# Embedding gathers, three-layer compressed interaction network, and an MLP head

A Trainium2 kernel in raw Bass, and a series of changes to it. Each change is traced through the code, then its result is given.

The kernel gathers 39 embedding fields for 2048 rows, lays them out in DRAM as `x0_rows`, and works through 64 chunks of 32 rows. Each chunk runs three interaction stages in the order stage 1 of c, stage 0 of c + 1, stage 2 of c, in groups of up to two tiles. VectorE makes each group's products; WHOLE groups go straight to TensorE, while split groups are first rounded into `high` by ScalarE and get their remainder in `low` from GpSimd or VectorE. ScalarE's `layer_out` applies bias and ReLU to the `z` banks and feeds the next stage, and VectorE sums the outputs over D in `sum_direct` and `sum_last`. Explicit semaphores with computed counts order everything, and an MLP over the collected features ends the kernel.

## The inputs

The reference program's inputs, by name, type and shape:

~~~text
dense_ctx: float32 [2048, 16]
ids: int32 [2048, 39]
tbl_0: float32 [1250, 16]
tbl_1: float32 [1250, 16]
tbl_2: float32 [12500, 16]
tbl_3: float32 [1250, 16]
tbl_4: float32 [125000, 16]
tbl_5: float32 [1000, 16]
tbl_6: float32 [1250, 16]
tbl_7: float32 [1250, 16]
tbl_8: float32 [125000, 16]
tbl_9: float32 [1250, 16]
tbl_10: float32 [1250, 16]
tbl_11: float32 [1250, 16]
tbl_12: float32 [1000, 16]
tbl_13: float32 [1250, 16]
tbl_14: float32 [1250, 16]
tbl_15: float32 [12500, 16]
tbl_16: float32 [1000, 16]
tbl_17: float32 [12500, 16]
tbl_18: float32 [1250, 16]
tbl_19: float32 [12500, 16]
tbl_20: float32 [1250, 16]
tbl_21: float32 [1250, 16]
tbl_22: float32 [12500, 16]
tbl_23: float32 [1250, 16]
tbl_24: float32 [12500, 16]
tbl_25: float32 [125000, 16]
tbl_26: float32 [12500, 16]
tbl_27: float32 [125000, 16]
tbl_28: float32 [125000, 16]
tbl_29: float32 [1000, 16]
tbl_30: float32 [12500, 16]
tbl_31: float32 [1250, 16]
tbl_32: float32 [1000, 16]
tbl_33: float32 [1250, 16]
tbl_34: float32 [125000, 16]
tbl_35: float32 [12500, 16]
tbl_36: float32 [1000, 16]
tbl_37: float32 [1250, 16]
tbl_38: float32 [1250, 16]
W_top1: float32 [272, 512]
b_top1: float32 [512]
W_top2: float32 [512, 256]
b_top2: float32 [256]
W_top3: float32 [256, 1]
L0_rec_w0: float32 [39, 39, 128]
L0_rec_w1: float32 [39, 64, 128]
L0_rec_w2: float32 [39, 64, 128]
L0_rec_b0: float32 [128]
L0_rec_b1: float32 [128]
L0_rec_b2: float32 [128]
~~~

## The kernel

This version passes the check below.

~~~python
from contextlib import ExitStack
import concourse.bass as bass
import concourse.mybir as mybir
import numpy as np
B, F, D = 2048, 39, 16
S, H = 128, 64
N = B * D
CB = 32
CN = CB * D
CHUNKS = B // CB
GB = 128
GATHERS = B // GB
PER_GATHER = GB // CB
SHIFTS = (F + 1) // 2
JT = 3
T0 = -(-SHIFTS // JT)
LAST0 = (SHIFTS - JT * (T0 - 1)) * F
XROWS = F + SHIFTS - 1
TK = -(-F // 2)
PAIR = 2
WHOLE, BY_POOL, BY_DVE = "whole", "low parts by GpSimd", "low parts by VectorE"
KINDS = {
    0: [BY_POOL, BY_DVE, BY_POOL, WHOLE],
    1: [WHOLE, BY_POOL, BY_DVE, BY_POOL, WHOLE, BY_POOL, WHOLE, BY_DVE, BY_POOL, WHOLE],
}
KINDS[2] = KINDS[1]
WHOLE_SLOTS, POOL_SLOTS, SPLIT_SLOTS = 3, 2, 5
AFTER, OUT2, XA, OUT0 = 9, 5, 2, 5
T1, T2 = 512, 256
CTX = 16
MB = 512
STAGED = {0: 0, 1: T0, 2: T0 + TK}
TURNED = T0 + 2 * TK
ALL_TILES = TURNED + T0
class Group:
    def __init__(self, stage, chunk, g, counts):
        total = T0 if stage == 0 else TK
        self.stage, self.chunk, self.g, self.kind = stage, chunk, g, KINDS[stage][g]
        self.tiles = range(PAIR * g, min(PAIR * (g + 1), total))
        self.ends_layer = self.tiles[-1] == total - 1
        self.rows = 128 if stage else (LAST0 if self.ends_layer else JT * F)
        self.split = self.kind != WHOLE
        self.n = counts["all"]
        self.k = counts["split"]
        self.of_kind = counts[self.kind]
        counts["all"] += 1
        counts["split"] += self.split
        counts[self.kind] += 1
        self.slot = self.of_kind % {WHOLE: WHOLE_SLOTS, BY_POOL: POOL_SLOTS, BY_DVE: 1}[self.kind]
        self.split_slot = self.k % SPLIT_SLOTS
def plan():
    counts = dict.fromkeys(("all", "split", WHOLE, BY_POOL, BY_DVE), 0)
    order = [(0, 0)]
    for c in range(CHUNKS):
        order += [(1, c)] + [(0, c + 1)] * (c + 1 < CHUNKS) + [(2, c)]
    return {(stage, c): [Group(stage, c, g, counts) for g in range(len(KINDS[stage]))]
            for stage, c in order}
PLAN = plan()
EVERY = [g for gs in PLAN.values() for g in gs]
SPLITS = [g for g in EVERY if g.split]
WHOLES = [g for g in EVERY if not g.split]
LIKE = 2
PER = {"all": sum(map(len, KINDS.values())),
       "split": sum(k != WHOLE for ks in KINDS.values() for k in ks),
       BY_POOL: sum(k == BY_POOL for ks in KINDS.values() for k in ks),
       BY_DVE: sum(k == BY_DVE for ks in KINDS.values() for k in ks)}
assert (PER["all"] - PER["split"]) % WHOLE_SLOTS == 0
assert PER[BY_POOL] % POOL_SLOTS == 0 and PER["split"] % SPLIT_SLOTS == 0
WHOLE_TILE, SPLIT_TILE = {}, {}
for _stage in range(3):
    for _group in PLAN[_stage, 0]:
        for _t in _group.tiles:
            _to = SPLIT_TILE if _group.split else WHOLE_TILE
            _to[_stage, _t] = len(_to)
def tower(nc, tables, ids, ctx_t, staged, wt1, wt1c, wt2, cols, out):
    f32, f32r, i32 = mybir.dt.float32, mybir.dt.float32r, mybir.dt.int32
    ALU, ACT, AX = mybir.AluOpType, mybir.ActivationFunctionType, mybir.AxisListType
    x0_dram = nc.dram_tensor("x0_rows", (XROWS, N), f32, kind="Internal").ap()
    feats_dram = nc.dram_tensor("feats_all", (128, 2, B), f32, kind="Internal").ap()
    with ExitStack() as stack:
        def sb(name, shape, dt=f32):
            return stack.enter_context(nc.sbuf_tensor(name, shape, dt))
        def bank(name, banks=1):
            return stack.enter_context(nc.psum_tensor(name, [128, banks * 512], f32))
        def sem(name):
            return stack.enter_context(nc.semaphore(name))
        w_whole = sb("w_whole", [128, len(WHOLE_TILE), S])
        w_high = sb("w_high", [128, len(SPLIT_TILE), S], f32r)
        w_low = sb("w_low", [128, len(SPLIT_TILE), S], f32r)
        cols_sb = sb("cols_sb", [128, 3 + T1 // 128 + 2 * (T2 // 128)])
        bias = [cols_sb[:, i:i + 1] for i in range(3)]
        bt1 = [cols_sb[:, 3 + i:4 + i] for i in range(4)]
        bt2 = [cols_sb[:, 7 + i:8 + i] for i in range(2)]
        wt3 = [cols_sb[:, 9 + i:10 + i] for i in range(2)]
        ids_sb = [sb(f"ids{i}", [GB, F], i32) for i in range(2)]
        rows_sb = [sb(f"rows{i}", [GB, F * D]) for i in range(2)]
        xh = [sb(f"xh{i}", [128, TK, CN]) for i in range(2)]
        xa = sb("xa", [JT * F, CN])
        xb = sb("xb", [JT * F, T0, CN])
        prod_whole = sb("prod_whole", [128, WHOLE_SLOTS, PAIR, CN])
        prod_pool = sb("prod_pool", [128, POOL_SLOTS, PAIR, CN])
        high = sb("high", [128, SPLIT_SLOTS, PAIR, CN], f32r)
        low = sb("low", [128, SPLIT_SLOTS, PAIR, CN], f32r)
        direct = sb("direct", [128, CN])
        last = sb("last", [128, CN])
        chunk_feats = [sb(f"chunk_feats{i}", [128, 2, CB]) for i in range(2)]
        stage_sb = xh[1][:, :, :].rearrange("p t n -> p (t n)")[:, 0:ALL_TILES * S].rearrange(
            "p (t s) -> p t s", s=S)
        flat = xh[0][:, :, :].rearrange("p t n -> p (t n)")
        n1, n2 = T1 // 128, T2 // 128
        wt1_sb = flat[:, 0:2 * T1].rearrange("p (i n) -> p i n", n=T1)
        wt2_sb = flat[:, 1024:1024 + n1 * T2].rearrange("p (i n) -> p i n", n=T2)
        wt1c_sb = flat[0:CTX, 2048:2048 + T1]
        ctx_sb = flat[0:CTX, 2560:2560 + B]
        feats = flat[:, 4608:4608 + 2 * B].rearrange("p (i b) -> p i b", b=B)
        h1 = xh[1][:, 0:n1, :]
        h2 = xh[1][:, n1:n1 + n2, :]
        y_sb = xh[1][0:1, 8:8 + B // MB, :]
        z = [bank(f"z{i}") for i in range(3)]
        xk = [bank("x1"), bank("x2")]
        xa_ps = bank("xa_ps")
        prod_dve = bank("prod_dve", PAIR)
        prod_dve_v = prod_dve[:, :].rearrange("p (i n) -> p i n", n=CN)
        mlp = [prod_dve[:, 0:512], prod_dve[:, 512:1024], xa_ps[:, :]]
        staged_loaded = sem("staged_loaded")
        cols_loaded = sem("cols_loaded")
        mlp_loaded = sem("mlp_loaded")
        w0_summed = sem("w0_summed")
        w_rounded = sem("w_rounded")
        w_ready = sem("w_ready")
        pads_cleared = sem("pads_cleared")
        ids_loaded = [sem(f"ids_loaded{i}") for i in range(2)]
        gather_begun = sem("gather_begun")
        gathered = [sem(f"gathered{i}") for i in range(2)]
        stored = [sem(f"stored{i}") for i in range(2)]
        xh_loaded = [sem(f"xh_loaded{i}") for i in range(2)]
        x0_loaded = sem("x0_loaded")
        xa_copied = sem("xa_copied")
        products_ready = sem("products_ready")
        high_ready = sem("high_ready")
        low_by_pool = sem("low_by_pool")
        low_by_dve = sem("low_by_dve")
        products_used = sem("products_used")
        relu_done = [sem(f"relu{i}_done") for i in range(3)]
        direct_summed = sem("direct_summed")
        feats_stored = [sem(f"feats_stored{i}") for i in range(2)]
        feats_loaded = [sem(f"feats_loaded{i}") for i in range(B // MB)]
        last_summed = sem("last_summed")
        hidden1_done = sem("hidden1_done")
        hidden1_relu = sem("hidden1_relu")
        hidden2_done = sem("hidden2_done")
        hidden2_relu = sem("hidden2_relu")
        y_done = sem("y_done")
        y_copied = sem("y_copied")
        y_stored = sem("y_stored")
        def groups(stage, c):
            return PLAN[stage, c if isinstance(c, int) else LIKE + (stage == 0)]
        def count(c, group, value, per):
            if isinstance(c, int):
                return value
            return (c - group.chunk) * PER[per] + value
        def wait_count(engine, semaphore, c, group, value, per):
            if value > 0:
                engine.wait_ge(semaphore, count(c, group, value, per))
        def wait_made(engine, stage, c):
            group = groups(stage, c)[-1]
            wait_count(engine, products_ready, c, group, group.n + 1, "all")
        def over_chunks(engine, step):
            step(0, 0)
            step(1, 1)
            with engine.Fori(1, CHUNKS // 2 - 1) as i:
                step(2 * i, 0)
                step(2 * i + 1, 1)
            step(CHUNKS - 2, 0)
            step(CHUNKS - 1, 1)
        block = stack.enter_context(nc.Block())
        @block.sync
        def _(sp):
            def load_ids(t, p):
                sp.dma_start(ids_sb[p][:, :], ids[bass.ds(t * GB, GB), :]).then_inc(ids_loaded[p], 16)
            def store_rows(t, p, uses):
                sp.wait_ge(gathered[p], uses * F * 16)
                src = rows_sb[p][:, :].rearrange("b (f d) -> b f d", d=D)
                dst = x0_dram.rearrange("f (b d) -> b f d", d=D)[bass.ds(t * GB, GB), :, :]
                sp.dma_start(dst[:, 0:F, :], src).then_inc(stored[p], 16)
                sp.dma_start(dst[:, F:XROWS, :], src[:, 0:XROWS - F, :]).then_inc(stored[p], 16)
            def load_pairs(c):
                col = x0_dram[:, bass.ds(c * CN, CN)]
                for jj in range(JT):
                    n = (SHIFTS - jj + JT - 1) // JT
                    at = slice(jj * F, (jj + 1) * F)
                    sp.dma_start(xa[at, :], col[0:F, :]).then_inc(x0_loaded, 16)
                    step = col.ap[0][0]
                    shifted = bass.AP(tensor=col.tensor, offset=col.offset + jj * step,
                                      ap=[[step, F], [JT * step, n], [1, CN]])
                    sp.dma_start(xb[at, 0:n, :], shifted).then_inc(x0_loaded, 16)
            def load_fields(c, p):
                col = x0_dram[:, bass.ds(c * CN, CN)]
                step = col.ap[0][0]
                for hh in range(2):
                    n = (F + 1 - hh) // 2
                    spread = bass.AP(tensor=col.tensor, offset=col.offset + hh * step,
                                     ap=[[0, H], [2 * step, n], [1, CN]])
                    sp.dma_start(xh[p][hh * H:(hh + 1) * H, 0:n, :], spread).then_inc(xh_loaded[p], 16)
            def store_feats(c, p):
                sp.wait_ge(direct_summed, c + 1)
                sp.wait_ge(last_summed, c + 1)
                sp.dma_start(feats_dram[:, :, bass.ds(c * CB, CB)],
                             chunk_feats[p][:, :, :]).then_inc(feats_stored[p], 16)
            def block_of_chunks(t, p, uses, first=False, next_ids=True, next_rows=True):
                sp.wait_ge(stored[p], uses * 32)
                for q in range(PER_GATHER):
                    c = PER_GATHER * t + q
                    if not (first and q == 0):
                        wait_made(sp, 0, c - 1)
                    load_pairs(c)
                    if not (first and q < 2):
                        wait_made(sp, 2, c - 2)
                    elif q == 1:
                        sp.wait_ge(pads_cleared, 2)
                    load_fields(c, q % 2)
                    if not (first and q < 3):
                        store_feats(c - 3, (q + 1) % 2)
                    if q == 0 and next_ids:
                        sp.wait_ge(gathered[p], uses * F * 16)
                        load_ids(t + 2, p)
                if next_rows:
                    store_rows(t + 1, 1 - p, uses if p == 0 else uses + 1)
            load_ids(0, 0)
            load_ids(1, 1)
            sp.dma_start(stage_sb, staged).then_inc(staged_loaded, 16)
            sp.dma_start(cols_sb[:, :], cols).then_inc(cols_loaded, 16)
            store_rows(0, 0, 1)
            block_of_chunks(0, 0, 1, first=True)
            block_of_chunks(1, 1, 1)
            with sp.Fori(1, GATHERS // 2 - 1) as i:
                block_of_chunks(2 * i, 0, i + 1)
                block_of_chunks(2 * i + 1, 1, i + 1)
            block_of_chunks(GATHERS - 2, 0, GATHERS // 2, next_ids=False)
            block_of_chunks(GATHERS - 1, 1, GATHERS // 2, next_ids=False, next_rows=False)
            wait_made(sp, 2, CHUNKS - 2)
            for dst, src in ((wt1_sb, wt1), (wt2_sb, wt2), (wt1c_sb, wt1c), (ctx_sb, ctx_t)):
                sp.dma_start(dst, src).then_inc(mlp_loaded, 16)
            for c in range(CHUNKS - 3, CHUNKS):
                store_feats(c, c % 2)
            for p in range(2):
                sp.wait_ge(feats_stored[p], 16 * CHUNKS // 2)
            for m in range(B // MB):
                at = slice(m * MB, (m + 1) * MB)
                sp.dma_start(feats[:, :, at], feats_dram[:, :, at]).then_inc(feats_loaded[m], 16)
            sp.wait_ge(y_copied, B // MB)
            sp.dma_start(out.rearrange("(m b) o -> o m b", b=MB), y_sb).then_inc(y_stored, 16)
            sp.wait_ge(y_stored, 16)
        @block.gpsimd
        def _(pool):
            def begin_gather(p, uses, first=False):
                pool.wait_ge(ids_loaded[p], uses * 16)
                if not first:
                    pool.wait_ge(stored[p], (uses - 1) * 32)
                pool.sem_inc(gather_begun, 1)
            def gather(p, f):
                pool.indirect_dma_start(
                    rows_sb[p][:, f * D:(f + 1) * D], None, tables[f],
                    bass.IndirectOffsetOnAxis(ap=ids_sb[p][:, f:f + 1], axis=0),
                ).then_inc(gathered[p], 16)
            def chunk(c, p=None, fields=()):
                fields = list(fields)
                stages = [(1, c), (0, c + 1), (2, c)]
                if isinstance(c, int) and c == CHUNKS - 1:
                    stages.pop(1)
                mine = [(g, at) for s, at in stages for g in groups(s, at) if g.kind == BY_POOL]
                for i, (g, at) in enumerate(mine):
                    low_parts(g, at)
                    share = -(-len(fields) // (len(mine) - i))
                    for _ in range(share):
                        gather(p, fields.pop(0))
            def low_parts(g, c):
                wait_count(pool, high_ready, c, g, g.k + 1, "split")
                n = len(g.tiles)
                pool.tensor_tensor(
                    low[0:g.rows, g.split_slot, 0:n, :], prod_pool[0:g.rows, g.slot, 0:n, :],
                    high[0:g.rows, g.split_slot, 0:n, :].bitcast(f32), ALU.subtract,
                ).then_inc(low_by_pool, 1)
            pool.memset(xh[0][H:128, TK - 1, :], 0.0).then_inc(pads_cleared, 1)
            begin_gather(0, 1, True)
            for f in range(F):
                gather(0, f)
            pool.wait_ge(w_ready, 1)
            pool.memset(xh[1][H:128, TK - 1, :], 0.0).then_inc(pads_cleared, 1)
            pool.wait_ge(pads_cleared, 2)
            begin_gather(1, 1, True)
            for g in groups(0, 0):
                if g.kind == BY_POOL:
                    low_parts(g, 0)
            half = (F + 1) // 2
            chunk(0, 1, range(half))
            chunk(1, 1, range(half, F))
            quarters = [range(F * q // PER_GATHER, F * (q + 1) // PER_GATHER) for q in range(PER_GATHER)]
            with pool.Fori(0, GATHERS // 2 - 1) as i:
                for p in range(2):
                    begin_gather(p, i + 2)
                    for q in range(PER_GATHER):
                        chunk(i * (2 * PER_GATHER) + (2 + PER_GATHER * p + q), p, quarters[q])
            for c in range(2 + PER_GATHER * (GATHERS - 2), CHUNKS):
                chunk(c)
        @block.vector
        def _(dve):
            def low_parts(g, c):
                wait_count(dve, high_ready, c, g, g.k + 1, "split")
                n = len(g.tiles)
                dve.tensor_tensor(
                    low[0:g.rows, g.split_slot, 0:n, :], prod_dve_v[0:g.rows, 0:n, :],
                    high[0:g.rows, g.split_slot, 0:n, :].bitcast(f32), ALU.subtract,
                ).then_inc(low_by_dve, 1)
            def products(stage, c, spread, shared, after=None):
                owed = None
                for g in groups(stage, c):
                    if g.kind == WHOLE:
                        into = prod_whole[:, g.slot, :, :]
                        if g.of_kind >= WHOLE_SLOTS:
                            wait_count(dve, products_used, c, g,
                                       WHOLES[g.of_kind - WHOLE_SLOTS].n + 1, "all")
                    elif g.kind == BY_POOL:
                        into = prod_pool[:, g.slot, :, :]
                        wait_count(dve, low_by_pool, c, g, g.of_kind - POOL_SLOTS + 1, BY_POOL)
                    else:
                        into = prod_dve_v
                        wait_count(dve, low_by_dve, c, g, g.of_kind, BY_DVE)
                    n = len(g.tiles)
                    t = slice(g.tiles[0], g.tiles[0] + n)
                    dve.tensor_tensor(
                        into[0:g.rows, 0:n, :], spread[0:g.rows, t, :],
                        shared[0:g.rows, :].unsqueeze(1).broadcast_to([g.rows, n, CN]), ALU.mult,
                    ).then_inc(products_ready, 1)
                    if owed:
                        low_parts(owed, c)
                    owed = g if g.kind == BY_DVE else None
                    if g.g == AFTER + 0 and after:
                        after()
                assert not owed
            def sum_over_d(into, src, done):
                dve.tensor_reduce(into, src[:, :].rearrange("p (b d) -> p b d", d=D),
                                  axis=AX.X, op=ALU.add).then_inc(done, 1)
            def sum_last(c, p):
                dve.wait_ge(relu_done[2], c + 1)
                sum_over_d(chunk_feats[p][:, 1, :], last, last_summed)
            def sum_direct(c, p):
                dve.wait_ge(relu_done[1], 3 * c + 3)
                if not isinstance(c, int) or c >= 2:
                    dve.wait_ge(feats_stored[p], 8 * (c - p))
                sum_over_d(chunk_feats[p][:, 0, :], direct, direct_summed)
            def layer0(c):
                dve.wait_ge(x0_loaded, (c + 1) * 2 * JT * 16)
                dve.wait_ge(xa_copied, c + 1)
                products(0, c, xb, xa_ps)
            def chunk(c, p):
                dve.wait_ge(xh_loaded[p], 16 * (c - p) + 32)
                dve.wait_ge(relu_done[0], 3 * c + 2)
                begun = isinstance(c, int) and c == 0
                products(1, c, xh[p], xk[0], None if begun else lambda: sum_last(c - 1, 1 - p))
                if not (isinstance(c, int) and c == CHUNKS - 1):
                    layer0(c + 1)
                dve.wait_ge(relu_done[1], 3 * c + 2)
                products(2, c, xh[p], xk[1], lambda: sum_direct(c, p))
            dve.wait_ge(staged_loaded, 16)
            dve.tensor_tensor(stage_sb[:, 0:T0, :], stage_sb[:, 0:T0, :],
                              stage_sb[:, TURNED:TURNED + T0, :], ALU.add).then_inc(w0_summed, 1)
            dve.wait_ge(w0_summed, 1)
            firsts = [g for stage in range(3) for g in PLAN[stage, 0]]
            def weight_tiles(g):
                n = len(g.tiles)
                to = (SPLIT_TILE if g.split else WHOLE_TILE)[g.stage, g.tiles[0]]
                at = STAGED[g.stage] + g.tiles[0]
                return slice(to, to + n), stage_sb[:, at:at + n, :]
            for g in firsts:
                to, src = weight_tiles(g)
                dve.tensor_copy((w_high if g.split else w_whole)[:, to, :], src).then_inc(w_rounded, 1)
            dve.wait_ge(w_rounded, len(firsts))
            for g in firsts:
                if g.split:
                    to, src = weight_tiles(g)
                    last_low = dve.tensor_tensor(w_low[:, to, :], src, w_high[:, to, :].bitcast(f32),
                                                 ALU.subtract)
            last_low.then_inc(w_ready, 1)
            dve.wait_ge(pads_cleared, 1)
            layer0(0)
            over_chunks(dve, chunk)
            sum_last(CHUNKS - 1, 1)
            for m in range(B // MB):
                dve.wait_ge(y_done, m + 1)
                dve.tensor_copy(y_sb[:, m, :], mlp[2][0:1, :]).then_inc(y_copied, 1)
        @block.tensor
        def _(pe):
            def contract(stage, c):
                if not (isinstance(c, int) and c == 0):
                    pe.wait_ge(relu_done[stage], (1 if stage == 2 else 3) * c)
                for g in groups(stage, c):
                    def mm(weights, table, src, i, is_last=False):
                        t = g.tiles[i]
                        return pe.matmul(
                            z[stage][:, :], weights[0:g.rows, table[stage, t], :],
                            src[0:g.rows, i, :], start=t == 0 and weights is not w_low and src is not lows,
                            stop=g.ends_layer and is_last)
                    every = range(len(g.tiles))
                    lows = None
                    if g.kind == WHOLE:
                        wait_count(pe, products_ready, c, g, g.n + 1, "all")
                        src = prod_whole[:, g.slot, :, :]
                        for i in every:
                            done = mm(w_whole, WHOLE_TILE, src, i, i == every[-1])
                    else:
                        wait_count(pe, high_ready, c, g, g.k + 1, "split")
                        highs = high[:, g.split_slot, :, :]
                        lows = low[:, g.split_slot, :, :]
                        for i in every:
                            mm(w_high, SPLIT_TILE, highs, i)
                            mm(w_low, SPLIT_TILE, highs, i)
                        made = low_by_pool if g.kind == BY_POOL else low_by_dve
                        wait_count(pe, made, c, g, g.of_kind + 1, g.kind)
                        for i in every:
                            done = mm(w_high, SPLIT_TILE, lows, i, i == every[-1])
                    done.then_inc(products_used, 1)
            def chunk(c, p):
                contract(1, c)
                if not (isinstance(c, int) and c == CHUNKS - 1):
                    contract(0, c + 1)
                contract(2, c)
            pe.wait_ge(w_ready, 1)
            contract(0, 0)
            over_chunks(pe, chunk)
            pe.wait_ge(mlp_loaded, 64)
            pe.wait_ge(cols_loaded, 16)
            for m in range(B // MB):
                at = slice(m * MB, (m + 1) * MB)
                pe.wait_ge(feats_loaded[m], 16)
                for j in range(n1):
                    k = n1 * m + j
                    if k >= 2:
                        pe.wait_ge(hidden1_relu, k - 1)
                    if m and j < 2:
                        pe.wait_ge(hidden2_relu, n2 * m - 1 + j)
                    js = slice(j * 128, (j + 1) * 128)
                    acc = mlp[k % 2]
                    pe.matmul(acc, wt1_sb[:, 0, js], feats[:, 0, at], start=True, stop=False)
                    pe.matmul(acc, wt1_sb[:, 1, js], feats[:, 1, at], start=False, stop=False)
                    pe.matmul(acc, wt1c_sb[:, js], ctx_sb[:, at], start=False,
                              stop=True).then_inc(hidden1_done, 1)
                pe.wait_ge(hidden1_relu, n1 * (m + 1))
                for j in range(n2):
                    js = slice(j * 128, (j + 1) * 128)
                    for i in range(n1):
                        mm = pe.matmul(mlp[j], wt2_sb[:, i, js], h1[:, i, :],
                                       start=i == 0, stop=i == n1 - 1)
                    mm.then_inc(hidden2_done, 1)
                pe.wait_ge(hidden2_relu, n2 * (m + 1))
                if m:
                    pe.wait_ge(y_copied, m)
                for i in range(n2):
                    mm = pe.matmul(mlp[2][0:1, :], wt3[i], h2[:, i, :], start=i == 0, stop=i == n2 - 1)
                mm.then_inc(y_done, 1)
        @block.scalar
        def _(act):
            def layer_out(stage, c):
                end = groups(stage, c)[-1]
                wait_count(act, products_used, c, end, end.n + 1, "all")
                begun = isinstance(c, int) and c == 0
                if stage == 2:
                    if not begun:
                        act.wait_ge(last_summed, c)
                    act.activation(last[:, :], z[2][:, :], ACT.Relu,
                                   bias=bias[2]).then_inc(relu_done[2], 1)
                    return
                if not begun:
                    wait_made(act, stage + 1, c - 1)
                feed = slice(0, H) if stage == 0 else slice(H, 128)
                leave = slice(H, 128) if stage == 0 else slice(0, H)
                for half in (slice(0, H), slice(H, 128)):
                    act.activation(xk[stage][half, :], z[stage][feed, :], ACT.Relu,
                                   bias=bias[stage][feed, :]).then_inc(relu_done[stage], 1)
                if stage == 0 and not begun:
                    act.wait_ge(direct_summed, c)
                act.activation(direct[leave, :], z[stage][leave, :], ACT.Relu,
                               bias=bias[stage][leave, :]).then_inc(relu_done[stage], 1)
            def copy_xa(c):
                act.wait_ge(x0_loaded, (c + 1) * 2 * JT * 16)
                if not (isinstance(c, int) and c == 0):
                    wait_made(act, 0, c - 1)
                act.activation(xa_ps[0:JT * F, :], xa[:, :], ACT.Copy).then_inc(xa_copied, 1)
            def round_group(g, c):
                wait_count(act, products_ready, c, g, g.n + 1, "all")
                if g.k >= SPLIT_SLOTS:
                    wait_count(act, products_used, c, g, SPLITS[g.k - SPLIT_SLOTS].n + 1, "all")
                n = len(g.tiles)
                src = prod_pool[:, g.slot, :, :] if g.kind == BY_POOL else prod_dve_v
                act.activation(high[0:g.rows, g.split_slot, 0:n, :], src[0:g.rows, 0:n, :],
                               ACT.Copy).then_inc(high_ready, 1)
            def round_stage(stage, c, between=()):
                between = dict(between)
                for i, g in enumerate(g for g in groups(stage, c) if g.split):
                    round_group(g, c)
                    if i in between:
                        between[i]()
            def chunk(c, p):
                final = isinstance(c, int) and c == CHUNKS - 1
                begun = isinstance(c, int) and c == 0
                during1 = {}
                if not begun:
                    during1[OUT2] = lambda: layer_out(2, c - 1)
                if not final:
                    during1[XA] = lambda: copy_xa(c + 1)
                round_stage(1, c, during1)
                if not final:
                    round_stage(0, c + 1)
                layer_out(1, c)
                round_stage(2, c, {} if final else {OUT0: lambda: layer_out(0, c + 1)})
            act.wait_ge(cols_loaded, 16)
            copy_xa(0)
            round_stage(0, 0)
            layer_out(0, 0)
            over_chunks(act, chunk)
            layer_out(2, CHUNKS - 1)
            for m in range(B // MB):
                for j in range(n1):
                    k = n1 * m + j
                    act.wait_ge(hidden1_done, k + 1)
                    if m and j == 0:
                        act.wait_ge(hidden2_done, n2 * m)
                    act.activation(h1[:, j, :], mlp[k % 2], ACT.Relu,
                                   bias=bt1[j]).then_inc(hidden1_relu, 1)
                for j in range(n2):
                    act.wait_ge(hidden2_done, n2 * m + j + 1)
                    if m and j == 0:
                        act.wait_ge(y_done, m)
                    act.activation(h2[:, j, :], mlp[j], ACT.Relu,
                                   bias=bt2[j]).then_inc(hidden2_relu, 1)
def kernel(**inputs):
    import concourse.bacc as bacc
    from concourse.bass_utils import run_bass_kernel_spmd
    a = {k: np.ascontiguousarray(np.asarray(v)) for k, v in inputs.items()}
    w0 = a["L0_rec_w0"]
    w0a = np.zeros((128, T0, S), w0.dtype)
    w0b = np.zeros((128, T0, S), w0.dtype)
    first = np.arange(F)
    for j in range(SHIFTS):
        second = (first + j) % F
        at = slice(j % JT * F, (j % JT + 1) * F)
        w0a[at, j // JT] = w0[first, second]
        if j:
            w0b[at, j // JT] = w0[second, first]
    def by_fields(w):
        tiles = np.zeros((2 * TK, H, w.shape[2]), w.dtype)
        tiles[:F] = w
        return np.ascontiguousarray(tiles.reshape(TK, 2 * H, w.shape[2]).transpose(1, 0, 2))
    def by_128(m):
        return np.ascontiguousarray(m.reshape(-1, 128, m.shape[1]).transpose(1, 0, 2))
    turned = np.r_[H:S, 0:H]
    wt1 = a["W_top1"]
    cols = np.concatenate(
        [a["L0_rec_b0"].reshape(1, S), a["L0_rec_b1"][turned].reshape(1, S),
         a["L0_rec_b2"].reshape(1, S), a["b_top1"].reshape(-1, 128), a["b_top2"].reshape(-1, 128),
         a["W_top3"].reshape(-1, 128)]).T
    arrays = {
        "ids": a["ids"],
        "ctx_t": np.ascontiguousarray(a["dense_ctx"].T),
        "staged": np.concatenate([w0a, by_fields(a["L0_rec_w1"][:, :, turned]),
                                  by_fields(a["L0_rec_w2"]), w0b], axis=1),
        "wt1": by_128(np.concatenate([wt1[H:2 * H], wt1[0:H], wt1[2 * H:4 * H]])),
        "wt1c": np.ascontiguousarray(wt1[4 * H:]),
        "wt2": by_128(a["W_top2"]),
        "cols": np.ascontiguousarray(cols),
    }
    names = list(arrays)
    for f in range(F):
        arrays[f"tbl_{f}"] = a[f"tbl_{f}"]
    nc = bacc.Bacc("TRN2", target_bir_lowering=False, num_devices=1)
    dram = {k: nc.dram_tensor(k, v.shape, mybir.dt.from_np(v.dtype), kind="ExternalInput").ap()
            for k, v in arrays.items()}
    out = nc.dram_tensor("out", (B, 1), mybir.dt.float32, kind="ExternalOutput").ap()
    tower(nc, [dram[f"tbl_{f}"] for f in range(F)], *[dram[k] for k in names], out)
    r = run_bass_kernel_spmd(nc, [arrays], core_ids=[0])
    return r.results[0]["out"]
~~~

## The check

Each version is built for the chip and then run in the instruction-level simulator with its race detector on. The run must end, and the outputs must be finite and agree with the reference within bounds. A version can fail by a data race (a PSUM bank conflict among them), a semaphore race, a deadlock, NaN or inf, wrong values, a read of memory that it has not written, or a refusal by the build. The simulator fills memory that was never written with NaN and refuses most reads of bytes that still belong to an earlier tile.

## Change 1, to the kernel above

~~~diff
--- before.py
+++ after.py
@@ -25,7 +25,7 @@
 }
 KINDS[2] = KINDS[1]
 WHOLE_SLOTS, POOL_SLOTS, SPLIT_SLOTS = 3, 2, 5
-AFTER, OUT2, XA, OUT0 = 9, 5, 2, 5
+AFTER, OUT2, XA, OUT0 = 5, 3, 2, 3
 T1, T2 = 512, 256
 CTX = 16
 MB = 512
@@ -335,7 +335,7 @@
                     if owed:
                         low_parts(owed, c)
                     owed = g if g.kind == BY_DVE else None
-                    if g.g == AFTER + 0 and after:
+                    if g.g == AFTER and after:
                         after()
                 assert not owed
             def sum_over_d(into, src, done):
@@ -505,14 +505,14 @@
                 begun = isinstance(c, int) and c == 0
                 during1 = {}
                 if not begun:
-                    during1[OUT2] = lambda: layer_out(2, c - 1)
+                    during1[1] = lambda: layer_out(2, c - 1)
                 if not final:
-                    during1[XA] = lambda: copy_xa(c + 1)
+                    during1[2] = lambda: copy_xa(c + 1)
                 round_stage(1, c, during1)
                 if not final:
                     round_stage(0, c + 1)
                 layer_out(1, c)
-                round_stage(2, c, {} if final else {OUT0: lambda: layer_out(0, c + 1)})
+                round_stage(2, c, {} if final else {1: lambda: layer_out(0, c + 1)})
             act.wait_ge(cols_loaded, 16)
             copy_xa(0)
             round_stage(0, 0)
~~~

The change moves VectorE's sums to after group 5 and hard-codes ScalarE's points: earlier ones for its two `layer_out` calls, the same one for `copy_xa`. Two things are to be checked: whether VectorE can reach `sum_direct(c)` while ScalarE waits for `direct_summed` in `layer_out(0, c + 1)`, and whether `relu_done[2]` reaches the count `sum_last(c - 1)` awaits without needing later products of that stage.

In stage 2 ScalarE rounds groups 1 and 2, then `layer_out(0, c + 1)` waits for `direct_summed` c + 1. VectorE must get through group 5 first. Group 3 waits for the low part of stage 0's group 2, group 5 for that of stage 2's group 1, and `low_parts` of group 2 for its `high_ready`: all are rounded by then. Group 4 waits for the use of stage 1's group 9, which `layer_out(1, c)` awaited too. That call also gave `relu_done[1]` 3c + 3. The `feats_stored` count comes from storing chunk c - 2, which waits on products and sums already made. `sum_direct(c)` is reachable.

In stage 1 `layer_out(2, c - 1)` follows split index 1, group 2, while `sum_last(c - 1)` follows group 5. ScalarE therefore needs no product past group 2. Its own waits are for the use of stage 2's group 9 of chunk c - 1, whose products and roundings are complete, and `last_summed` c - 1, from `sum_last(c - 2)`. `relu_done[2]` reaches c.

Verdict: it passes the check.

Result: the version passed the check.

## Change 2, to the kernel above

~~~diff
--- before.py
+++ after.py
@@ -24,8 +24,8 @@
     1: [WHOLE, BY_POOL, BY_DVE, BY_POOL, WHOLE, BY_POOL, WHOLE, BY_DVE, BY_POOL, WHOLE],
 }
 KINDS[2] = KINDS[1]
-WHOLE_SLOTS, POOL_SLOTS, SPLIT_SLOTS = 3, 2, 5
-AFTER, OUT2, XA, OUT0 = 9, 5, 2, 5
+WHOLE_SLOTS, POOL_SLOTS, SPLIT_SLOTS = 3, 5, 3
+AFTER, OUT2, XA, OUT0 = 5, 3, 2, 3
 T1, T2 = 512, 256
 CTX = 16
 MB = 512
~~~

The change gives `prod_pool` five slots and `high` and `low` three, and moves the sums and the `layer_out` calls earlier. Two things are to be checked: whether `round_group` can always obtain the `products_used` count for its reused `high` slot without a circular wait, and whether `layer_out(2, c - 1)` needs only products that VectorE makes before `sum_last(c - 1)`.

A chunk has 15 split groups and 10 BY_POOL groups, so 3 and 5 slots divide evenly. `round_group` of split k waits for TensorE's use of split k - 3. In stage 1, groups 1, 2, 3 wait on stage 2's groups 5, 7, 8 of chunk c - 1, and groups 5, 7, 8 on stage 1's 1, 2, 3. VectorE's low part of group 2 follows group 3's product and needs only group 2's `high`. Stage 0's three wait on stage 1's 5, 7, 8, stage 2's first three on stage 0's, and its last three on its own first three. TensorE enters the stages on `relu_done` counts from `layer_out(1, c - 1)`, `layer_out(0, c)` and `layer_out(2, c - 1)`, each earlier on ScalarE than a rounding that depends on it. Every wait points backwards.

`OUT2` 3 puts `layer_out(2, c - 1)` after group 5's rounding, and `AFTER` 5 puts `sum_last(c - 1)` after group 5's product. To get there VectorE needs group 2's `high` and the low part of stage 2's group 3, five BY_POOL groups back. No later product is needed. In stage 2, `OUT0` 3 and `sum_direct(c)` meet at group 5 likewise: its product precedes both.

Verdict: it passes the check.

Result: the version passed the check.

## Change 3, on top of change 1

~~~diff
--- before.py
+++ after.py
@@ -76,7 +76,6 @@
     f32, f32r, i32 = mybir.dt.float32, mybir.dt.float32r, mybir.dt.int32
     ALU, ACT, AX = mybir.AluOpType, mybir.ActivationFunctionType, mybir.AxisListType
     x0_dram = nc.dram_tensor("x0_rows", (XROWS, N), f32, kind="Internal").ap()
-    feats_dram = nc.dram_tensor("feats_all", (128, 2, B), f32, kind="Internal").ap()
     with ExitStack() as stack:
         def sb(name, shape, dt=f32):
             return stack.enter_context(nc.sbuf_tensor(name, shape, dt))
@@ -103,7 +102,7 @@
         low = sb("low", [128, SPLIT_SLOTS, PAIR, CN], f32r)
         direct = sb("direct", [128, CN])
         last = sb("last", [128, CN])
-        chunk_feats = [sb(f"chunk_feats{i}", [128, 2, CB]) for i in range(2)]
+        feats = sb("feats", [128, 2, B])
         stage_sb = xh[1][:, :, :].rearrange("p t n -> p (t n)")[:, 0:ALL_TILES * S].rearrange(
             "p (t s) -> p t s", s=S)
         flat = xh[0][:, :, :].rearrange("p t n -> p (t n)")
@@ -112,7 +111,6 @@
         wt2_sb = flat[:, 1024:1024 + n1 * T2].rearrange("p (i n) -> p i n", n=T2)
         wt1c_sb = flat[0:CTX, 2048:2048 + T1]
         ctx_sb = flat[0:CTX, 2560:2560 + B]
-        feats = flat[:, 4608:4608 + 2 * B].rearrange("p (i b) -> p i b", b=B)
         h1 = xh[1][:, 0:n1, :]
         h2 = xh[1][:, n1:n1 + n2, :]
         y_sb = xh[1][0:1, 8:8 + B // MB, :]
@@ -143,8 +141,6 @@
         products_used = sem("products_used")
         relu_done = [sem(f"relu{i}_done") for i in range(3)]
         direct_summed = sem("direct_summed")
-        feats_stored = [sem(f"feats_stored{i}") for i in range(2)]
-        feats_loaded = [sem(f"feats_loaded{i}") for i in range(B // MB)]
         last_summed = sem("last_summed")
         hidden1_done = sem("hidden1_done")
         hidden1_relu = sem("hidden1_relu")
@@ -202,11 +198,6 @@
                     spread = bass.AP(tensor=col.tensor, offset=col.offset + hh * step,
                                      ap=[[0, H], [2 * step, n], [1, CN]])
                     sp.dma_start(xh[p][hh * H:(hh + 1) * H, 0:n, :], spread).then_inc(xh_loaded[p], 16)
-            def store_feats(c, p):
-                sp.wait_ge(direct_summed, c + 1)
-                sp.wait_ge(last_summed, c + 1)
-                sp.dma_start(feats_dram[:, :, bass.ds(c * CB, CB)],
-                             chunk_feats[p][:, :, :]).then_inc(feats_stored[p], 16)
             def block_of_chunks(t, p, uses, first=False, next_ids=True, next_rows=True):
                 sp.wait_ge(stored[p], uses * 32)
                 for q in range(PER_GATHER):
@@ -219,8 +210,6 @@
                     elif q == 1:
                         sp.wait_ge(pads_cleared, 2)
                     load_fields(c, q % 2)
-                    if not (first and q < 3):
-                        store_feats(c - 3, (q + 1) % 2)
                     if q == 0 and next_ids:
                         sp.wait_ge(gathered[p], uses * F * 16)
                         load_ids(t + 2, p)
@@ -241,13 +230,6 @@
             wait_made(sp, 2, CHUNKS - 2)
             for dst, src in ((wt1_sb, wt1), (wt2_sb, wt2), (wt1c_sb, wt1c), (ctx_sb, ctx_t)):
                 sp.dma_start(dst, src).then_inc(mlp_loaded, 16)
-            for c in range(CHUNKS - 3, CHUNKS):
-                store_feats(c, c % 2)
-            for p in range(2):
-                sp.wait_ge(feats_stored[p], 16 * CHUNKS // 2)
-            for m in range(B // MB):
-                at = slice(m * MB, (m + 1) * MB)
-                sp.dma_start(feats[:, :, at], feats_dram[:, :, at]).then_inc(feats_loaded[m], 16)
             sp.wait_ge(y_copied, B // MB)
             sp.dma_start(out.rearrange("(m b) o -> o m b", b=MB), y_sb).then_inc(y_stored, 16)
             sp.wait_ge(y_stored, 16)
@@ -335,20 +317,18 @@
                     if owed:
                         low_parts(owed, c)
                     owed = g if g.kind == BY_DVE else None
-                    if g.g == AFTER and after:
+                    if g.g == 2 and after:
                         after()
                 assert not owed
             def sum_over_d(into, src, done):
                 dve.tensor_reduce(into, src[:, :].rearrange("p (b d) -> p b d", d=D),
                                   axis=AX.X, op=ALU.add).then_inc(done, 1)
-            def sum_last(c, p):
+            def sum_last(c):
                 dve.wait_ge(relu_done[2], c + 1)
-                sum_over_d(chunk_feats[p][:, 1, :], last, last_summed)
-            def sum_direct(c, p):
+                sum_over_d(feats[:, 1, bass.ds(c * CB, CB)], last, last_summed)
+            def sum_direct(c):
                 dve.wait_ge(relu_done[1], 3 * c + 3)
-                if not isinstance(c, int) or c >= 2:
-                    dve.wait_ge(feats_stored[p], 8 * (c - p))
-                sum_over_d(chunk_feats[p][:, 0, :], direct, direct_summed)
+                sum_over_d(feats[:, 0, bass.ds(c * CB, CB)], direct, direct_summed)
             def layer0(c):
                 dve.wait_ge(x0_loaded, (c + 1) * 2 * JT * 16)
                 dve.wait_ge(xa_copied, c + 1)
@@ -357,11 +337,11 @@
                 dve.wait_ge(xh_loaded[p], 16 * (c - p) + 32)
                 dve.wait_ge(relu_done[0], 3 * c + 2)
                 begun = isinstance(c, int) and c == 0
-                products(1, c, xh[p], xk[0], None if begun else lambda: sum_last(c - 1, 1 - p))
+                products(1, c, xh[p], xk[0], None if begun else lambda: sum_last(c - 1))
                 if not (isinstance(c, int) and c == CHUNKS - 1):
                     layer0(c + 1)
                 dve.wait_ge(relu_done[1], 3 * c + 2)
-                products(2, c, xh[p], xk[1], lambda: sum_direct(c, p))
+                products(2, c, xh[p], xk[1], lambda: sum_direct(c))
             dve.wait_ge(staged_loaded, 16)
             dve.tensor_tensor(stage_sb[:, 0:T0, :], stage_sb[:, 0:T0, :],
                               stage_sb[:, TURNED:TURNED + T0, :], ALU.add).then_inc(w0_summed, 1)
@@ -385,7 +365,7 @@
             dve.wait_ge(pads_cleared, 1)
             layer0(0)
             over_chunks(dve, chunk)
-            sum_last(CHUNKS - 1, 1)
+            sum_last(CHUNKS - 1)
             for m in range(B // MB):
                 dve.wait_ge(y_done, m + 1)
                 dve.tensor_copy(y_sb[:, m, :], mlp[2][0:1, :]).then_inc(y_copied, 1)
@@ -430,9 +410,10 @@
             over_chunks(pe, chunk)
             pe.wait_ge(mlp_loaded, 64)
             pe.wait_ge(cols_loaded, 16)
+            pe.wait_ge(direct_summed, CHUNKS)
+            pe.wait_ge(last_summed, CHUNKS)
             for m in range(B // MB):
                 at = slice(m * MB, (m + 1) * MB)
-                pe.wait_ge(feats_loaded[m], 16)
                 for j in range(n1):
                     k = n1 * m + j
                     if k >= 2:
~~~

The change keeps all features in a full-size SBUF tensor `feats`, drops the trip through `feats_dram`, and calls the sums after group 2. Two things are to be checked: whether `sum_last` and `sum_direct` wait only on ScalarE work that needs no product after group 2, and whether `feats` fits in usable SBUF beside the other tensors.

In `products`, group 2 is a BY_DVE group, and `after` runs once its product is issued. In stage 1 ScalarE rounds groups 1 and 2 and then runs `layer_out(2, c - 1)`, which gives `relu_done[2]` c for `sum_last(c - 1)`. `sum_direct(c)` needs `relu_done[1]` 3c + 3, from `layer_out(1, c)`, issued before stage 2's rounding begins. Neither needs a product after group 2 of the stage in which the sum is called, so the first place holds.

In the version it starts from, `feats` was a view into `xh[0]`. Now it is its own tensor of 2 × 2048 × 4 = 16,384 bytes per partition, while `chunk_feats` gives back 512. Ahead of it stand `xh` 81,920, `high` and `low` 40,960, `w_high` and `w_low` 30,720, `xb` 14,336, `prod_whole` 12,288, `w_whole` 8,704, `prod_pool` 8,192, `xa`, `direct` and `last` 6,144, and `rows_sb`, `ids_sb` and `cols_sb` 5,348.

These make 208,612 bytes, and `feats` raises the sum to 224,996. The Trainium skill, "SBUF — State Buffer", leaves about 208 KiB, 212,992 bytes, after the descriptor scratch. The allocation of `feats` cannot be met, so the build refuses the kernel.

Verdict: the build refuses it.

Result: the version was refused by the build.

~~~text
AssertionError: ran out of SBUF while allocating tensor feats (dt.float32[128, 2, 2048]); need 16384B, have 4192B (base=225152, top=229344)
  line 560, in kernel: tower(nc, [dram[f"tbl_{f}"] for f in range(F)], *[dram[k] for k in names], out)
  line 105, in tower: feats = sb("feats", [128, 2, B])
  line 81, in sb: return stack.enter_context(nc.sbuf_tensor(name, shape, dt))
~~~
